# A change to a kernel

A Trainium2 kernel in raw Bass. Each change is traced through the code before it is run; then its result is given, and at the end why.

## The inputs

The reference program's inputs, by name, type and shape:

~~~text
x: float32 [8, 128, 512]
ctx_4096: float32 [8, 128, 512]
mask_BxSxS2_bk0: bool [8, 128, 128]
mask_BxSxS2_ff0: float32 [8, 128, 128]
L0_xattn_position_bias: float32 [32, 128, 128]
L0_xattn_ln_weight: float32 [512]
L0_xattn_w_q: float32 [4096, 512]
L0_xattn_w_k: float32 [4096, 512]
L0_xattn_w_v: float32 [4096, 512]
L0_xattn_w_out: float32 [512, 4096]
L0_ffn_W_org: float32 [512, 512]
L0_ffn_lora_down: float32 [8, 512, 64]
L0_ffn_lora_up: float32 [8, 64, 512]
L0_ffn_lora_keys: float32 [8, 128]
L0_ffn_Wq: float32 [128, 512]
L1_xattn_Wq: float32 [512, 512]
L1_xattn_Wk: float32 [512, 128]
L1_xattn_Wv: float32 [512, 128]
L1_xattn_Wo: float32 [512, 512]
L1_ffn_Wq: float32 [64, 512]
L1_ffn_Wr: float32 [48, 64]
L1_ffn_aux_keys: float32 [128, 64]
L1_ffn_aux_values: float32 [128, 512]
L1_ffn_Wvd: float32 [32, 512]
L1_ffn_Wvu: float32 [512, 32]
L1_ffn_Wu1: float32 [128, 512]
L1_ffn_bu1: float32 [128]
L1_ffn_Wu2: float32 [1, 128]
L1_ffn_bu2: float32 [1]
L1_ffn_gate_w1: float32 []
L1_ffn_gate_bias: float32 []
L1_ffn_log_rel: float32 [128]
L2_xattn_conv_w: float32 [1, 2, 7]
L2_xattn_bn_gamma: float32 [1]
L2_xattn_bn_beta: float32 [1]
L2_ffn_W_base: float32 [512, 512]
L2_ffn_b_base: float32 [512]
L2_ffn_W_router: float32 [8, 512]
L2_ffn_lora_A: float32 [8, 16, 512]
L2_ffn_lora_B: float32 [8, 512, 16]
L3_xattn_wq: float32 [512, 4096]
L3_xattn_wk: float32 [512, 1024]
L3_xattn_wv: float32 [512, 1024]
L3_xattn_wo: float32 [4096, 512]
L3_ffn_route_w: float32 [8, 512]
L3_ffn_A: float32 [8, 16, 512]
L3_ffn_Bw: float32 [8, 512, 16]
~~~

## The kernel

This version passes the check below. Parts that the changes do not touch are left out, as marked.

~~~python
import numpy as np
import concourse.bass as bass
from concourse import mybir
from contextlib import ExitStack
F32 = mybir.dt.float32
F32R = mybir.dt.float32r
U8 = mybir.dt.uint8
ALU = mybir.AluOpType
ACT = mybir.ActivationFunctionType
AX = mybir.AxisListType
P = 128
B = 8
D = 512
DC = D // P
T = B * P
BH = B // 2
HALF = BH * P
# ... lines 18 to 20 left out
def wait(eng, sem, value):
    if not (isinstance(value, int) and value <= 0):
        eng.wait_ge(sem, value)
def product(pe, out, lhs, rhs, start, stop):
    if len(lhs) == 1:
        return pe.matmul(out, lhs[0], rhs[0], start=start, stop=stop)
    pe.matmul(out, lhs[0], rhs[0], start=start, stop=False)
    pe.matmul(out, lhs[0], rhs[1], start=False, stop=False)
    return pe.matmul(out, lhs[1], rhs[0], start=False, stop=stop)
def as_f32(ap):
    return ap.bitcast(F32)
class Core:
    def __init__(self, nc, ctx):
        self.nc, self.ctx = nc, ctx
        self.held = []
        self.x = self.sb(ctx, "x", [P, B, D])
        self.ident = self.sb(ctx, "ident", [P, P])
        self.neg_half = self.sb(ctx, "neg_half", [P, B])
        self.stats = self.sb(ctx, "stats", [P, B, 6])
        self.mv = self.sb(ctx, "mv", [P, B, 2])
# ... lines 41 to 47 stand in the diff
        self.var_done = self.sem("var_done")
        self.rstd_done = self.sem("rstd_done")
# ... lines 50 to 55 left out
    def hold_first(self, ctx):
        self.cin = self.pair(ctx, "ctx", [P, DC, T])
    def hold_kv(self, ctx):
        self.l1_wkv = self.pair(ctx, "l1_wkv", [P, DC, 2 * P])
        self.l1_kv_split = self.sem("l1_kv_split")
    def hold_second(self, ctx):
        self.cin2 = self.pair(ctx, "ctx2", [P, DC, T])
        self.ctx2_split = self.sem("ctx2_split")
    def statistics(self, dve, b):
        dve.bn_stats(self.stats[:, b, :], self.x[:, b, :]).then_inc(self.stats_done, 1)
    def sb(self, ctx, name, shape, dt=F32):
        return ctx.enter_context(self.nc.sbuf_tensor(name, shape, dt))
    def pair(self, ctx, name, shape):
        return (self.sb(ctx, name + "_hi", shape, F32R), self.sb(ctx, name + "_lo", shape, F32R))
    def sem(self, name):
        handle = self.nc.alloc_semaphore(name=name)
        self.held.append(handle)
        return handle
# ... lines 74 to 78 left out
def norm_stage(core, xn, xt, loads, act_first=None, pool_then=None, act_then=None, dve_then=None):
    nc, n, n_split = core.nc, core.norms, core.split_norms
    core.norms += 1
    split = isinstance(xt, tuple)
    core.split_norms += split
    with nc.Block() as block:
# ... lines 85 to 88 left out
        def _(dve):
# ... lines 90 to 95 left out
            for b in range(B):
                dve.tensor_scalar(xn[:, b, :], core.x[:, b, :], core.mv[:, b, 0:1], core.rstd[:, b:b + 1],
# ... lines 98 to 151 left out
def l0_attention(core, dram):
    nc, x, bank = core.nc, core.x, core.bank
    with ExitStack() as ctx:
        sb = lambda name, shape, dt=F32: core.sb(ctx, "l0x_" + name, shape, dt)
        pair = lambda name, shape: core.pair(ctx, "l0x_" + name, shape)
        sem = lambda name: core.sem("l0x_" + name)
        qin = pair("qin", [P, DC, T])
        cin = core.cin
        w_qk = [pair("w_qk0", [P, 2, DC, P]), pair("w_qk1", [P, 2, DC, P])]
        w_v = pair("w_v", [P, DC, 2 * P])
        w_o = pair("w_o", [P, 2, D])
# ... lines 163 to 166 left out
        probs_t = sb("probs_t", [P, B, P])
# ... lines 168 to 170 left out
        top, row_sum, inv_sum = sb("top", [P, B]), sb("row_sum", [P, B]), sb("inv_sum", [P, B])
        idle = sb("idle", [P, 1])
        work, top8 = sb("work", [P, TPT, P]), sb("top8", [P, TPT, 8])
        var2, r2, shift = sb("var2", [P, B]), sb("r2", [P, B]), sb("shift", [P, B])
# ... lines 175 to 182 left out
        probs = [sb("probs0", [P, B, P]), sb("probs1", [P, B, P])]
# ... lines 184 to 199 left out
        exp_done, sum_ok, inv_done, probs_ready = sem("exp_done"), sem("sum_ok"), sem("inv_done"), sem("probs_ready")
        t_full, t_act, t_dve = sem("t_full"), sem("t_act"), sem("t_dve")
# ... lines 202 to 215 left out
        def turns(body, eng):
            body(0, True, False)
            with eng.Fori(1, N - 1) as t:
                body(t, False, False)
            body(N - 1, False, True)
        with nc.Block() as block:
            @block.sync
            def _(sp):
# ... lines 224 to 252 left out
                def turn(t, first, last):
# ... lines 254 to 277 left out
                def split_low(i, raw, w, hi, ready):
                    f = flat4 if len(raw.shape) == 4 else flat
                    pool.wait_ge(hi, i + 1)
                    pool.tensor_tensor(f(w[1]), f(raw), as_f32(f(w[0])), ALU.subtract).then_inc(ready, 1)
# ... lines 282 to 371 left out
                def scores(h, needed):
                    pe.wait_ge(ring_drained, needed)
                    wait(pe, scores_read, 2 * h)
                    for half in range(2):
                        for y in range(BH):
                            t = slice((half * BH + y) * P, (half * BH + y + 1) * P)
                            mm = product(pe, bank[4 + half][:, y * P:(y + 1) * P], [q[:, t]], [k[:, t]], True, True)
                        mm.then_inc(scores_full, 1)
                def transpose_probs(h, j):
                    pe.wait_ge(probs_ready, h + 1)
                    wait(pe, h_drained, 2 * h)
                    for half in range(2):
                        for y in range(BH):
                            mm = pe.transpose(bank[6 + half][:, y * P:(y + 1) * P], probs[j][:, half * BH + y, :],
                                              core.ident[:, :])
                        mm.then_inc(t_full, 1)
                def weigh_values(h, v, j):
                    for half in range(2):
                        pe.wait_ge((t_act, t_dve)[half], h + 1)
                        for y in range(BH):
                            b = half * BH + y
                            mm = product(pe, bank[6 + half][:, y * P:(y + 1) * P], [v[:, b, j * P:(j + 1) * P]],
                                         [probs_t[:, b, :]], True, True)
                        mm.then_inc(h_full, 1)
                def project_out(i, at):
                    pe.wait_ge(o_ready, i + 1)
                    pe.wait_ge(h_drained, 4 * i + 4)
                    for b in range(B):
                        wait(pe, ring_drained, at + b - 3)
                        for j in range(2):
                            mm = product(pe, bank[b % 4][:, :], [heads[s][:, j, b * P:(b + 1) * P] for s in range(2)],
                                         [w_o[s][:, j, :] for s in range(2)], j == 0, j == 1)
                        mm.then_inc(ring_full, 1)
# ... lines 405 to 479 left out
                def copy_probs(h):
                    act.wait_ge(t_full, 2 * h + 1)
                    act.activation(probs_t[:, 0:BH, :], bank[6][:, :].rearrange("p (b n) -> p b n", b=BH), ACT.Copy
                                   ).then_inc(t_act, 1)
# ... lines 484 to 543 left out
            def _(dve):
# ... lines 545 to 572 left out
                def copy_probs(h):
                    dve.wait_ge(t_full, 2 * h + 2)
                    dve.tensor_copy(probs_t[:, BH:B, :], bank[7][:, :].rearrange("p (b n) -> p b n", b=BH)
                                    ).then_inc(t_dve, 1)
# ... lines 577 to 582 left out
                def add_out(at, b):
                    dve.wait_ge(ring_full, at + b + 1)
                    dve.tensor_tensor(x[:, b, :], x[:, b, :], bank[b % 4][:, :], ALU.add).then_inc(ring_drained, 1)
# ... lines 586 to 684 left out
                def turn(t, first, last):
# ... lines 686 to 703 left out
def l0_ffn(core, dram):
    nc, x, bank = core.nc, core.x, core.bank
    E, R, EC = 8, 64, 4
    with ExitStack() as ctx:
        sb = lambda name, shape, dt=F32: core.sb(ctx, "l0f_" + name, shape, dt)
        sem = lambda name: core.sem("l0f_" + name)
        pair = lambda name, shape: core.pair(ctx, "l0f_" + name, shape)
        xn, xt = sb("xn", [P, B, D]), pair("xt", [P, DC, T])
        w_q, keys = pair("w_q", [P, DC, P]), sb("keys", [P, E])
# ... lines 713 to 717 left out
        top, total, inv = sb("top", [B, 1]), sb("total", [B, 1]), sb("inv", [B, 1])
# ... lines 719 to 752 left out
        scores_full, top_done, exp_done, inv_done = sem("scores_full"), sem("top_done"), sem("exp_done"), sem("inv_done")
# ... lines 754 to 756 left out
        scale = 1.0 / float(np.sqrt(P))
        with nc.Block() as block:
# ... lines 759 to 819 left out
            def _(act):
# ... lines 821 to 823 left out
                act.activation(query[:, :], query_parts[:, :], ACT.Copy, scale=1.0 / P).then_inc(query_done, 1)
                act.wait_ge(top_done, 1)
                act.activation(exps[:, :], bank[3][0:B, 0:E], ACT.Exp, bias=top[:, :], scale=scale,
                               accum_out=total[:, :]).then_inc(exp_done, 1)
# ... lines 828 to 830 left out
            def _(dve):
                for half in range(2):
                    dve.wait_ge(query_full, half + 1)
                    dve.tensor_reduce(query_parts[:, half * BH:(half + 1) * BH],
                                      bank[half][:, :].rearrange("p (b t) -> p b t", b=BH), AX.X, ALU.add
                                      ).then_inc(parts_done, 1)
                dve.wait_ge(scores_full, 1)
                dve.tensor_reduce(top[:, :], bank[3][0:B, 0:E], AX.X, ALU.max).then_inc(raw_done, 1)
                dve.wait_ge(raw_done, 1)
                dve.tensor_scalar(top[:, :], top[:, :], -scale, None, ALU.mult).then_inc(top_done, 1)
                dve.wait_ge(exp_done, 1)
                dve.reciprocal(inv[:, :], total[:, :]).then_inc(inv_done, 1)
                dve.wait_ge(inv_done, 1)
                dve.tensor_scalar(coef, exps[:, :].rearrange("b (e o) -> b e o", o=1).to_broadcast([B, E, R]),
                                  inv[:, 0:1], None, ALU.mult).then_inc(coef_done, 1)
# ... lines 846 to 849 left out
                for n in range(8):
                    j, half = n // 2, n % 2
                    dve.wait_ge(ring_full, n + 1)
                    dve.tensor_tensor(h[0][:, j, half * HALF:(half + 1) * HALF].rearrange("p (b t) -> p b t", b=BH),
                                      bank[4 + n % 4][:, :].rearrange("p (b t) -> p b t", b=BH),
                                      coef_t[:, j, half * BH:(half + 1) * BH].rearrange("p (b o) -> p b o", o=1)
                                      .to_broadcast([P, BH, P]), ALU.mult).then_inc(h_hi, 1)
                    dve.wait_ge(h_hi, n + 1)
                    for y in range(BH):
                        b = half * BH + y
                        last = dve.scalar_tensor_tensor(
                            h[1][:, j, b * P:(b + 1) * P], bank[4 + n % 4][:, y * P:(y + 1) * P], coef_t[:, j, b:b + 1],
                            as_f32(h[0][:, j, b * P:(b + 1) * P]), ALU.mult, ALU.subtract)
                    last.then_inc(ring_drained, 1)
                for b in range(B):
                    dve.wait_ge(ring_full, 8 + b + 1)
                    dve.tensor_tensor(x[:, b, :], x[:, b, :], bank[4 + b % 4][:, :], ALU.add).then_inc(ring_drained, 1)
                    dve.wait_ge(ring_drained, 8 + b + 1)
# ... lines 868 to 875 stand in the diff
    core.norms += 1
    with ExitStack() as ctx:
# ... lines 878 to 915 stand in the diff
                sp.dma_start(raw[:, :, :], dram["L1x_wq"]).then_inc(raw_loaded, 16)
                sp.wait_ge(w_ready, 1)
                sp.wait_ge(raw_loaded, 16)
# ... lines 919 to 925 stand in the diff
                                   pattern=[[-HD, KV]], channel_multiplier=1).then_inc(made, 1)
# ... lines 927 to 981 stand in the diff
                    mm.then_inc(core.xt_full, 1)
                pe.wait_ge(w_ready, 1)
                for half in range(2):
                    pe.wait_ge(core.xt_copied, B * n_norm + (half + 1) * BH)
                    for g in range(G):
                        for c in range(DC):
# ... lines 988 to 1061 stand in the diff
                act.activation(w_q[0][:, :, :], raw[:, :, :], ACT.Copy).then_inc(w_hi, 1)
# ... lines 1063 to 1068 stand in the diff
                                   bank[xt_bank(b)][:, :].rearrange("p (c t) -> p c t", c=DC), ACT.Copy).then_inc(xt_hi, 1)
                act.wait_ge(raw_loaded, 32)
                act.activation(w_o[0][:, :, :], raw[:, :, :], ACT.Copy).then_inc(w_hi, 1)
# ... lines 1072 to 1102 stand in the diff
                dve.wait_ge(core.mv_done, B * (n_norm + 1))
                dve.tensor_scalar_add(core.var_eps[:, :], core.mv[:, :, 1], EPS).then_inc(core.var_done, 1)
                for half in range(2):
                    dve.wait_ge(kt_hi, half + 1)
                    dve.tensor_tensor(kt[1][:, half_of(half)], bank[half][:, :], as_f32(kt[0][:, half_of(half)]),
                                      ALU.subtract).then_inc(kt_done, 1)
                dve.wait_ge(core.rstd_done, n_norm + 1)
# ... lines 1110 to 1120 stand in the diff
                                      bank[xt_bank(b)][:, :].rearrange("p (c t) -> p c t", c=DC),
                                      as_f32(xt[0][:, :, b * P:(b + 1) * P]), ALU.subtract).then_inc(core.xt_copied, 1)
# ... lines 1123 to 1187 stand in the diff
    TAU_LOW, TAU_HIGH, EARLY_EXIT = 0.5, 2.0, 0.05
    TAKEN = -3e38
    GELU = float(np.sqrt(2.0 / np.pi))
    with ExitStack() as ctx:
        sb = lambda name, shape, dt=F32: core.sb(ctx, "l1f_" + name, shape, dt)
        sem = lambda name: core.sem("l1f_" + name)
        xn, xt = sb("xn", [P, B, D]), sb("xt", [P, DC, T])
        w_q, w_r, keys = sb("w_q", [P, DC, BOT]), sb("w_r", [BOT, RD]), sb("keys", [BOT, SLOTS])
# ... lines 1196 to 1199 left out
        ones = sb("ones", [P, P])
# ... lines 1201 to 1204 left out
        top8, top, total = sb("top8", [P, B, TOPK]), sb("top", [P, B]), sb("total", [P, B])
# ... lines 1206 to 1208 left out
        names = (("L1f_wq", w_q), ("L1f_wr", w_r), ("L1f_keys", keys), ("L1f_values", values), ("L1f_wvd", w_vd),
                 ("L1f_wvu", w_vu), ("L1f_wu1", w_u1), ("L1f_wu2", w_u2), ("L1f_consts", consts), ("L1f_log_rel", log_rel))
        def loads(sp):
            for name, t in names:
                sp.dma_start(t[tuple(slice(None) for _ in t.shape)], dram[name]).then_inc(loaded, 16)
        norm_stage(core, xn, xt, loads)
        small_full, small_done, table_full, table_done = (sem("small_full"), sem("small_done"), sem("table_full"),
                                                          sem("table_done"))
        q_full, q_done, rq_full, rq_done = sem("q_full"), sem("q_done"), sem("rq_full"), sem("rq_done")
# ... lines 1218 to 1221 left out
        attn_step, top_done, exp_done = sem("attn_step"), sem("top_done"), sem("exp_done")
        t_full, t_done, aux_full, aux_read = sem("t_full"), sem("t_done"), sem("aux_full"), sem("aux_read")
# ... lines 1224 to 1227 left out
        with nc.Block() as block:
            @block.gpsimd
            def _(pool):
                pool.memset(ones[:, :], 1.0).then_inc(ones_done, 1)
                for b in range(B):
                    pool.tensor_tensor(x[:, b, :], x[:, b, :], xn[:, b, :], ALU.add).then_inc(y_added, 1)
# ... lines 1234 to 1398 left out
def l2_attention(core, dram):
    nc, x, bank = core.nc, core.x, core.bank
# ... lines 1401 to 1404 left out
    with ExitStack() as ctx:
        sb = lambda name, shape, dt=F32: core.sb(ctx, "l2x_" + name, shape, dt)
        sem = lambda name: core.sem("l2x_" + name)
        xn, xt = sb("xn", [P, B, D]), sb("xt", [P, DC, T])
# ... lines 1409 to 1416 left out
        small_loaded, made, const_done = sem("small_loaded"), sem("made"), sem("const_done")
# ... lines 1418 to 1574 left out
def routed_ffn(core, dram, name, top_k, softmax, base, scaling, out=None):
    nc, x, bank = core.nc, core.x, core.bank
    E, R = 8, 16
    with ExitStack() as ctx:
        sb = lambda n, shape, dt=F32: core.sb(ctx, name + "_" + n, shape, dt)
        sem = lambda n: core.sem(name + "_" + n)
        xn, xt = sb("xn", [P, B, D]), sb("xt", [P, DC, T])
        w_a, w_b = sb("w_a", [P, DC, P + E]), sb("w_b", [P, D])
        p, wide, wide2 = sb("p", [P, B, E]), sb("wide", [P, B, E, E]), sb("wide2", [P, B, E, E])
        before = sb("before", [P, 1, E, E])
        red, rank, weight = sb("red", [P, B]), sb("rank", [P, B, E]), sb("weight", [P, B, E])
        h, ht = sb("h", [P, B, E, R]), sb("ht", [P, T])
        loaded, base_loaded, made, before_done = sem("loaded"), sem("base_loaded"), sem("made"), sem("before_done")
# ... lines 1588 to 1600 left out
        a_full, a_read, step, exp_in, exp_out = sem("a_full"), sem("a_read"), sem("step"), sem("exp_in"), sem("exp_out")
        h_done, t_full, t_done, o_full, o_read, biased = (sem("h_done"), sem("t_full"), sem("t_done"), sem("o_full"),
                                                          sem("o_read"), sem("biased"))
# ... lines 1604 to 1730 left out
    nc, x, bank = core.nc, core.x, core.bank
    GROUPS, G = 8, 4
    HP = P // 2
    SCALE = 1.0 / float(np.sqrt(P))
    with ExitStack() as ctx:
        sb = lambda name, shape, dt=F32: core.sb(ctx, "l3x_" + name, shape, dt)
        pair = lambda name, shape: core.pair(ctx, "l3x_" + name, shape)
        sem = lambda name: core.sem("l3x_" + name)
        qin, cin = pair("qin", [P, DC, T]), core.cin2
        raw_kv, raw_q, raw_o = sb("raw_kv", [P, 2, DC, P]), sb("raw_q", [P, 2, DC, P]), sb("raw_o", [P, 2, D])
        w_kv = pair("w_kv", [P, 2, DC, P])
        w_q = [pair("w_q0", [P, 2, DC, P]), pair("w_q1", [P, 2, DC, P])]
        w_o = pair("w_o", [P, 2, D])
        kv_loaded, kv_hi, kv_ready = sem("kv_loaded"), sem("kv_hi"), sem("kv_ready")
        q_loaded, q_hi, q_ready = sem("q_loaded"), sem("q_hi"), sem("q_ready")
# ... lines 1746 to 1765 left out
        k, vt, v = sb("k", [P, T]), sb("vt", [P, T]), sb("v", [P, B, P])
# ... lines 1767 to 1769 left out
        probs = [sb("probs0", [P, B, P]), sb("probs1", [P, B, P])]
        probs_t = sb("probs_t", [P, B, P])
        heads = [pair("heads01", [P, 2, T]), pair("heads23", [P, 2, T])]
        mask = sb("mask", [P, B, P])
        top, row_sum, inv_sum = sb("top", [P, B]), sb("row_sum", [P, B]), sb("inv_sum", [P, B])
# ... lines 1775 to 1780 left out
        exp_done, inv_done, probs_ready = sem("exp_done"), sem("inv_done"), sem("probs_ready")
        t_full, t_act, t_dve = sem("t_full"), sem("t_act"), sem("t_dve")
        v_full, v_act, v_dve = sem("v_full"), sem("v_act"), sem("v_dve")
# ... lines 1784 to 1795 left out
        def turns(body, eng):
            body(0, True, False)
            with eng.Fori(1, N - 1) as g:
                body(g, False, False)
            body(N - 1, False, True)
# ... lines 1801 to 1813 left out
                def turn(g, first, last):
                    load_o(2 * g)
                    if not last:
                        sp.wait_ge(kv_ready, g + 1)
                        sp.dma_start(raw_kv[:, :, :, :], dram["L3_kv"][g + 1, :, :, :, :]).then_inc(kv_loaded, 16)
                        load_q(2 * g + 2, g + 1, 0)
                    load_o(2 * g + 1)
                    if not last:
                        load_q(2 * g + 3, g + 1, 1)
# ... lines 1823 to 1827 left out
                def split_low(n, raw, w, hi, ready):
                    f = flat4 if len(raw.shape) == 4 else flat
                    pool.wait_ge(hi, n + 1)
                    pool.tensor_tensor(f(w[1]), f(raw), as_f32(f(w[0])), ALU.subtract).then_inc(ready, 1)
# ... lines 1832 to 1889 left out
                def transpose_probs(h, j):
                    pe.wait_ge(probs_ready, h + 1)
                    wait(pe, h_drained, 2 * h)
                    for half in range(2):
                        for y in range(BH):
                            mm = pe.transpose(bank[6 + half][:, y * P:(y + 1) * P], probs[j % 2][:, half * BH + y, :],
                                              core.ident[:, :])
                        mm.then_inc(t_full, 1)
                def weigh_values(h):
                    for half in range(2):
                        pe.wait_ge((t_act, t_dve)[half], h + 1)
                        for y in range(BH):
                            b = half * BH + y
                            mm = product(pe, bank[6 + half][:, y * P:(y + 1) * P], [v[:, b, :]], [probs_t[:, b, :]],
                                         True, True)
                        mm.then_inc(h_full, 1)
# ... lines 1906 to 1969 left out
                def copy_probs(h):
                    act.wait_ge(t_full, 2 * h + 1)
                    act.activation(probs_t[:, 0:BH, :], bank[6][:, :].rearrange("p (b n) -> p b n", b=BH), ACT.Copy
                                   ).then_inc(t_act, 1)
# ... lines 1974 to 2043 left out
                def copy_probs(h):
                    dve.wait_ge(t_full, 2 * h + 2)
                    dve.tensor_copy(probs_t[:, BH:B, :], bank[7][:, :].rearrange("p (b n) -> p b n", b=BH)
                                    ).then_inc(t_dve, 1)
# ... lines 2048 to 2054 left out
                def add_out(at, batches, first_bank, final=False):
                    for n, b in enumerate(batches):
                        dve.wait_ge(ring_full, at + n + 1)
                        dve.tensor_tensor(x[:, b, :], x[:, b, :], bank[(first_bank + n) % 4][:, :], ALU.add
                                          ).then_inc(ring_drained, 1)
                        if final:
                            dve.wait_ge(ring_drained, at + n + 1)
                            core.statistics(dve, b)
# ... lines 2063 to 2104 left out
    ctx = ExitStack()
    with ctx:
        core = Core(nc, ctx)
# ... lines 2108 to 2181 left out
~~~

## The check

Each version is built for the chip and then run in the instruction-level simulator with its race detector on. The run must end, and the outputs must be finite and agree with the reference within bounds. A version can fail by a data race, a semaphore race, a deadlock, NaN or inf, wrong values, a read of memory that it has not written, or a refusal by the build. The simulator fills memory that was never written with NaN and refuses most reads of bytes that still belong to an earlier tile.

## Change 1, to the kernel above

~~~diff
--- before.py
+++ after.py
@@ -41,7 +41,8 @@
         self.var_eps = self.sb(ctx, "var_eps", [P, B])
         self.rstd = self.sb(ctx, "rstd", [P, B])
         self.crucial = self.sb(ctx, "crucial", [P, DC * B, P], U8)
-        self.bank = [ctx.enter_context(nc.psum_tensor(f"bank{n}", [P, 512], F32)) for n in range(8)]
+        self.psum = ctx.enter_context(nc.psum_tensor("bank", [P, 8, 512], F32))
+        self.bank = [self.psum[:, n, :] for n in range(8)]
         self.const_ready = self.sem("const_ready")
         self.stats_done = self.sem("stats_done")
         self.mv_done = self.sem("mv_done")
@@ -868,8 +869,11 @@
                     core.statistics(dve, b)
 L1_GROUPS, L1_QUERIES, L1_DIM = 8, 4, 16
 def l1_attention(core, dram):
-    nc, x, bank = core.nc, core.x, core.bank
+    nc, x, bank, psum = core.nc, core.x, core.bank, core.psum
     KV, G, HD = L1_GROUPS, L1_QUERIES, L1_DIM
+    ROWS, COLS = 64, 32
+    ROW_TILES, COL_TILES = P // ROWS, P // COLS
+    UNITS = B * G
     SCALE = 1.0 / float(np.sqrt(HD))
     w_kv = core.l1_wkv
     n_norm = core.norms
@@ -878,38 +882,36 @@
         sb = lambda name, shape, dt=F32: core.sb(ctx, "l1x_" + name, shape, dt)
         pair = lambda name, shape: core.pair(ctx, "l1x_" + name, shape)
         sem = lambda name: core.sem("l1x_" + name)
-        xn, xt = sb("xn", [P, B, D]), pair("xt", [P, DC, T])
+        xn = sb("xn", [P, B, D])
         w_q, w_o = pair("w_q", [P, DC, D]), pair("w_o", [P, G, D])
         raw = sb("raw", [P, DC, D])
         raw_loaded, w_hi, w_ready = sem("raw_loaded"), sem("w_hi"), sem("w_ready")
         q = core.cin
-        kt = pair("kt", [P, T])
-        v = sb("v", [P, B, KV, HD + 1])
-        same = sb("same", [P, KV])
-        kd = [pair(f"kd{j}", [P, KV, P]) for j in range(2)]
-        qb = [pair(f"qb{j}", [P, G, P]) for j in range(2)]
+        kd = pair("kd", [P, BH, T])
+        v = sb("v", [P, B, KV, COLS])
+        ones = sb("ones", [P, 2, COLS])
+        same, select = sb("same", [P, KV]), sb("select", [P, BH])
         top = [sb(f"top{n}", [P, KV]) for n in range(2)]
+        with ExitStack() as early:
+            xt, kt = core.pair(early, "l1x_xt", [P, DC, T]), core.pair(early, "l1x_kt", [P, T])
+            vt = core.sb(early, "l1x_vt", [P, T])
+        probs_t = [sb(f"probs_t{n}", [P, KV, G, P]) for n in range(2)]
         probs = [sb(f"probs{n}", [P, KV, P]) for n in range(2)]
-        probs_t = [sb(f"probs_t{n}", [P, KV, P]) for n in range(2)]
-        inv = sb("inv", [P, KV])
-        a, at = sb("a", [P, G, KV, HD]), pair("at", [P, G, P])
-        made, same_ready, ones_ready = sem("made"), sem("same_ready"), sem("ones_ready")
-        kt_full, kt_hi, kt_done, v_full, v_done = (sem("kt_full"), sem("kt_hi"), sem("kt_done"), sem("v_full"),
-                                                   sem("v_done"))
+        inv, a, at = sb("inv", [P, G, P]), sb("a", [P, G, P]), pair("at", [P, G, P])
+        made, same_ready, select_ready = sem("made"), sem("same_ready"), sem("select_ready")
+        filled, ones_ready = sem("filled"), sem("ones_ready")
+        kt_full, kt_hi, kt_done, kd_done = sem("kt_full"), sem("kt_hi"), sem("kt_done"), sem("kd_done")
+        vt_full, vt_done, v_full, v_done = sem("vt_full"), sem("vt_done"), sem("v_full"), sem("v_done")
         xt_hi, q_full, q_hi, q_done = sem("xt_hi"), sem("q_full"), sem("q_hi"), sem("q_done")
-        batch_ready = sem("batch_ready")
         s_full, top_done, shifted, exp_done = sem("s_full"), sem("top_done"), sem("shifted"), sem("exp_done")
-        t_full, t_done, a_full, inv_done, a_done = (sem("t_full"), sem("t_done"), sem("a_full"), sem("inv_done"),
-                                                    sem("a_done"))
-        at_full, at_hi, at_done, o_full, o_done = (sem("at_full"), sem("at_hi"), sem("at_done"), sem("o_full"),
-                                                   sem("o_done"))
+        t_full, t_done = sem("t_full"), sem("t_done")
+        sums_full, a_full, inv_done, a_done = sem("sums_full"), sem("a_full"), sem("inv_done"), sem("a_done")
+        at_hi, at_done, o_full, o_done = sem("at_hi"), sem("at_done"), sem("o_full"), sem("o_done")
         xt_bank = lambda b: (b + BH) % B
         q_bank = lambda half, g: bank[xt_bank(half * BH + g)]
         half_of = lambda half: slice(half * HALF, (half + 1) * HALF)
-        def turns(body, eng):
-            body(0, True)
-            with eng.Fori(1, B // 2) as t:
-                body(t, False)
+        def score_banks(u):
+            return psum[:, 2 * (u % 2):2 * (u % 2) + 2, :].rearrange("p r (m k) -> p (r m) k", m=BH)
         with nc.Block() as block:
             @block.sync
             def _(sp):
@@ -919,7 +921,6 @@
                 sp.dma_start(raw[:, :, :], dram["L1x_wo"]).then_inc(raw_loaded, 16)
             @block.gpsimd
             def _(pool):
-                pool.memset(v[:, :, :, :], 1.0).then_inc(ones_ready, 1)
                 pool.memset(same[:, :], 1.0).then_inc(made, 1)
                 pool.wait_ge(made, 1)
                 pool.affine_select(out=same[:, :], in_=same[:, :], compare_op=ALU.is_ge, fill=0.0, base=0,
@@ -927,55 +928,50 @@
                 pool.wait_ge(made, 2)
                 pool.affine_select(out=same[:, :], in_=same[:, :], compare_op=ALU.is_ge, fill=0.0, base=HD - 1,
                                    pattern=[[HD, KV]], channel_multiplier=-1).then_inc(same_ready, 1)
+                pool.wait_ge(same_ready, 1)
+                pool.tensor_tensor(select[:, :], same[:, 0:BH], same[:, BH:KV], ALU.add).then_inc(select_ready, 1)
                 pool.wait_ge(core.var_done, n_norm + 1)
                 pool.tensor_tensor(core.rstd[:, :], core.var_eps[:, :], core.neg_half[:, :], ALU.pow
                                    ).then_inc(core.rstd_done, 1)
-                for n, w in enumerate((w_q, w_o)):
+                def split_low(n, w):
                     pool.wait_ge(w_hi, n + 1)
                     pool.tensor_tensor(w[1][:, :, :], raw[:, :, :], as_f32(w[0][:, :, :]), ALU.subtract
                                        ).then_inc(w_ready, 1)
-                pool.wait_ge(same_ready, 1)
-                pool.wait_ge(kt_done, 2)
-                def prepare(b, j):
-                    wait(pool, s_full, G * (b - 1))
-                    tokens = bass.ds(b * P, P)
+                split_low(0, w_q)
+                pool.memset(v[:, :, :, :], 0.0).then_inc(filled, 1)
+                pool.memset(ones[:, :, :], 0.0).then_inc(filled, 1)
+                pool.wait_ge(select_ready, 1)
+                for half in range(2):
+                    pool.wait_ge(kt_done, half + 1)
                     for s in range(2):
-                        pool.tensor_tensor(kd[j][s][:, :, :],
-                                           as_f32(kt[s][:, tokens]).rearrange("p (o k) -> p o k", o=1)
-                                           .to_broadcast([P, KV, P]),
-                                           same[:, :].rearrange("p (n o) -> p n o", o=1).to_broadcast([P, KV, P]),
-                                           ALU.mult)
-                    if isinstance(b, int):
-                        pool.wait_ge(q_done, G if b == 0 else 2 * G)
-                    for s in range(2):
-                        last = pool.tensor_copy(qb[j][s][:, :, :], as_f32(q[s][:, :, tokens]))
-                    last.then_inc(batch_ready, 1)
-                def turn(t, first):
-                    prepare(2 * t, 0)
-                    prepare(2 * t + 1, 1)
-                turns(turn, pool)
+                        pool.tensor_tensor(kd[s][:, :, half_of(half)],
+                                           as_f32(kt[s][:, half_of(half)]).rearrange("p (o k) -> p o k", o=1)
+                                           .to_broadcast([P, BH, HALF]),
+                                           select[:, :].rearrange("p (s o) -> p s o", o=1).to_broadcast([P, BH, HALF]),
+                                           ALU.mult).then_inc(kd_done, 1)
+                pool.wait_ge(filled, 2)
+                for m in range(2):
+                    pool.memset(ones[:, m, m * HD:(m + 1) * HD], 1.0).then_inc(ones_ready, 1)
+                split_low(1, w_o)
+                for b in range(B):
+                    pool.wait_ge(at_hi, b + 1)
+                    pool.tensor_tensor(at[1][:, :, :], a[:, :, :], as_f32(at[0][:, :, :]), ALU.subtract
+                                       ).then_inc(at_done, 1)
             @block.tensor
             def _(pe):
                 pe.wait_ge(core.l1_kv_split, 1)
-                for half in range(2):
-                    for c in range(DC):
-                        mm = product(pe, bank[half][:, :], [w_kv[s][:, c, 0:P] for s in range(2)],
-                                     [core.cin[s][:, c, half_of(half)] for s in range(2)], c == 0, c == DC - 1)
-                    mm.then_inc(kt_full, 1)
-                for half in range(2):
-                    for y in range(BH):
-                        b = half * BH + y
+                for n, done in enumerate((kt_full, vt_full)):
+                    for half in range(2):
                         for c in range(DC):
-                            mm = product(pe, bank[2 + half][:, y * P:(y + 1) * P],
-                                         [core.cin[s][:, c, b * P:(b + 1) * P] for s in range(2)],
-                                         [w_kv[s][:, c, P:2 * P] for s in range(2)], c == 0, c == DC - 1)
-                    mm.then_inc(v_full, 1)
+                            mm = product(pe, bank[2 * n + half][:, :], [w_kv[s][:, c, n * P:(n + 1) * P] for s in range(2)],
+                                         [core.cin[s][:, c, half_of(half)] for s in range(2)], c == 0, c == DC - 1)
+                        mm.then_inc(done, 1)
                 for b in range(B):
                     pe.wait_ge(core.xn_done, B * n_norm + b + 1)
                     if b == BH:
                         pe.wait_ge(kt_done, 2)
                     if b == BH + 2:
-                        pe.wait_ge(v_done, 2)
+                        pe.wait_ge(vt_done, 2)
                     for c in range(DC):
                         mm = pe.transpose(bank[xt_bank(b)][:, c * P:(c + 1) * P], xn[:, b, c * P:(c + 1) * P],
                                           core.ident[:, :])
@@ -988,74 +984,71 @@
                             mm = product(pe, q_bank(half, g)[:, :], [w_q[s][:, c, g * P:(g + 1) * P] for s in range(2)],
                                          [xt[s][:, c, half_of(half)] for s in range(2)], c == 0, c == DC - 1)
                         mm.then_inc(q_full, 1)
-                def scores(b, j, g):
-                    wait(pe, shifted, G * b + g - 1)
-                    if g == 0:
-                        pe.wait_ge(batch_ready, b + 1)
-                    for n in range(2):
-                        mm = product(pe, bank[2 * (g % 2) + n][:, :], [qb[j][s][:, g, :] for s in range(2)],
-                                     [kd[j][s][:, n * BH:(n + 1) * BH, :].rearrange("p n k -> p (n k)") for s in range(2)],
-                                     True, True)
+                pe.wait_ge(q_done, G)
+                pe.wait_ge(vt_done, 2)
+                for half in range(2):
+                    for y in range(BH):
+                        b = half * BH + y
+                        mm = pe.transpose(bank[4 + half][:, y * P:(y + 1) * P], vt[:, b * P:(b + 1) * P], core.ident[:, :])
+                    mm.then_inc(v_full, 1)
+                def scores(u):
+                    b, g = u // G, u % G
+                    tokens = slice(b * P, (b + 1) * P)
+                    wait(pe, shifted, u - 1)
+                    for n, (ql, kl) in enumerate(((0, 0), (1, 0), (0, 1))):
+                        for r in range(ROW_TILES):
+                            rows = slice(r * ROWS, (r + 1) * ROWS)
+                            mm = pe.matmul(bank[2 * (u % 2) + r][:, :].rearrange("p (m k) -> p m k", m=BH),
+                                           q[ql][rows, g, tokens], kd[kl][rows, :, tokens], start=n == 0, stop=n == 2)
                     mm.then_inc(s_full, 1)
-                def transpose_probs(b, g):
-                    pe.wait_ge(exp_done, G * b + g + 1)
-                    wait(pe, t_done, 2 * (G * b + g))
+                def transpose_probs(u):
+                    pe.wait_ge(exp_done, u + 1)
+                    wait(pe, t_done, u)
                     for m in range(KV):
-                        mm = pe.transpose(bank[4 + m // BH][:, (m % BH) * P:(m % BH + 1) * P], probs[g % 2][:, m, :],
+                        mm = pe.transpose(bank[4 + m // BH][:, (m % BH) * P:(m % BH + 1) * P], probs[u % 2][:, m, :],
                                           core.ident[:, :])
-                        if m % BH == BH - 1:
-                            mm.then_inc(t_full, 1)
-                def weigh_values(b, g):
-                    wait(pe, a_done, G * b + g)
-                    for m in range(KV):
-                        if m % BH == 0:
-                            pe.wait_ge(t_done, 2 * (G * b + g) + m // BH + 1)
-                        mm = product(pe, bank[6][:, m * (HD + 1):(m + 1) * (HD + 1)], [probs_t[g % 2][:, m, :]],
-                                     [v[:, bass.ds(b, 1), m, :].rearrange("p o d -> p (o d)")], True, True)
-                    mm.then_inc(a_full, 1)
-                def transpose_result(b):
-                    pe.wait_ge(a_done, G * b + G)
+                    mm.then_inc(t_full, 1)
+                def weigh(b, bk, weights, full):
+                    pe.wait_ge(t_done, G * b + G)
+                    for m in range(2):
+                        for j in range(COL_TILES):
+                            n = 2 * j + m
+                            mm = pe.matmul(bank[bk][j * COLS:(j + 1) * COLS, :].rearrange("p (g t) -> p g t", g=G),
+                                           weights(n), probs_t[b % 2][:, n, :, :], start=m == 0, stop=m == 1)
+                    mm.then_inc(full, 1)
+                def add_up(b):
                     wait(pe, o_done, b)
-                    for g in range(G):
-                        mm = pe.transpose(bank[7][:, g * P:(g + 1) * P], a[:, g, :, :].rearrange("p n d -> p (n d)"),
-                                          core.ident[:, :])
-                    mm.then_inc(at_full, 1)
+                    weigh(b, 7, lambda n: ones[:, n % 2, :], sums_full)
+                def weigh_values(b):
+                    wait(pe, a_done, b)
+                    weigh(b, 6, lambda n: v[:, b, n, :], a_full)
                 def project_out(b):
+                    pe.wait_ge(inv_done, b + 1)
                     pe.wait_ge(at_done, b + 1)
                     for g in range(G):
                         mm = product(pe, bank[7][:, :], [at[s][:, g, :] for s in range(2)],
                                      [w_o[s][:, g, :] for s in range(2)], g == 0, g == G - 1)
                     mm.then_inc(o_full, 1)
-                def batch(b, j, first):
-                    scores(b, j, 0)
-                    if not first:
-                        weigh_values(b - 1, 2)
-                        transpose_probs(b - 1, 3)
-                    scores(b, j, 1)
-                    if not first:
-                        weigh_values(b - 1, 3)
-                    transpose_probs(b, 0)
-                    scores(b, j, 2)
-                    if not first:
-                        transpose_result(b - 1)
-                    weigh_values(b, 0)
-                    transpose_probs(b, 1)
-                    scores(b, j, 3)
-                    if not first:
-                        project_out(b - 1)
-                    weigh_values(b, 1)
-                    transpose_probs(b, 2)
-                def turn(t, first):
-                    batch(2 * t, 0, first)
-                    batch(2 * t + 1, 1, False)
                 pe.wait_ge(q_done, 2 * G)
+                pe.wait_ge(kd_done, 4)
+                scores(0)
+                scores(1)
+                pe.wait_ge(v_done, 4)
                 pe.wait_ge(w_ready, 2)
-                turns(turn, pe)
-                weigh_values(B - 1, 2)
-                transpose_probs(B - 1, 3)
-                weigh_values(B - 1, 3)
-                transpose_result(B - 1)
-                project_out(B - 1)
+                pe.wait_ge(ones_ready, 2)
+                for u in range(2, UNITS + 8):
+                    if u < UNITS:
+                        scores(u)
+                    if u - 2 < UNITS:
+                        transpose_probs(u - 2)
+                    b, phase = (u - 6) // G, (u - 6) % G
+                    if 0 <= b < B:
+                        if phase == 0:
+                            add_up(b)
+                        if phase == 1:
+                            weigh_values(b)
+                        if phase == 3:
+                            project_out(b)
             @block.scalar
             def _(act):
                 act.wait_ge(raw_loaded, 16)
@@ -1063,6 +1056,9 @@
                 for half in range(2):
                     act.wait_ge(kt_full, half + 1)
                     act.activation(kt[0][:, half_of(half)], bank[half][:, :], ACT.Copy).then_inc(kt_hi, 1)
+                for half in range(2):
+                    act.wait_ge(vt_full, half + 1)
+                    act.activation(vt[:, half_of(half)], bank[2 + half][:, :], ACT.Copy).then_inc(vt_done, 1)
                 for b in range(B):
                     act.wait_ge(core.xt_full, B * n_norm + b + 1)
                     act.activation(xt[0][:, :, b * P:(b + 1) * P],
@@ -1072,31 +1068,30 @@
                 for half in range(2):
                     for g in range(G):
                         act.wait_ge(q_full, half * G + g + 1)
-                        act.activation(q[0][:, g, half_of(half)], q_bank(half, g)[:, :], ACT.Copy).then_inc(q_hi, 1)
-                def batch(b, first):
-                    for g in range(G):
-                        act.wait_ge(shifted, G * b + g + 1)
-                        act.activation(probs[g % 2][:, :, :], probs[g % 2][:, :, :], ACT.Exp, scale=SCALE
-                                       ).then_inc(exp_done, 1)
-                        if g == 1 and not first:
-                            result_high(b - 1)
-                        for n in range(2):
-                            act.wait_ge(t_full, 2 * (G * b + g) + n + 1)
-                            act.activation(probs_t[g % 2][:, n * BH:(n + 1) * BH, :],
-                                           bank[4 + n][:, :].rearrange("p (m k) -> p m k", m=BH), ACT.Copy
-                                           ).then_inc(t_done, 1)
+                        act.activation(q[0][:, g, half_of(half)], q_bank(half, g)[:, :], ACT.Copy, scale=SCALE
+                                       ).then_inc(q_hi, 1)
+                def copy_probs(u):
+                    b, g = u // G, u % G
+                    act.wait_ge(t_full, u + 1)
+                    wait(act, sums_full, b - 1)
+                    wait(act, a_full, b - 1)
+                    act.activation(probs_t[b % 2][:, :, g, :], psum[:, 4:6, :].rearrange("p h (m k) -> p (h m) k", m=BH),
+                                   ACT.Copy).then_inc(t_done, 1)
                 def result_high(b):
-                    act.wait_ge(at_full, b + 1)
-                    act.activation(at[0][:, :, :], bank[7][:, :].rearrange("p (g t) -> p g t", g=G), ACT.Copy
-                                   ).then_inc(at_hi, 1)
-                def turn(t, first):
-                    batch(2 * t, first)
-                    batch(2 * t + 1, False)
-                turns(turn, act)
-                result_high(B - 1)
+                    act.wait_ge(a_done, b + 1)
+                    wait(act, o_full, b)
+                    act.activation(at[0][:, :, :], a[:, :, :], ACT.Copy).then_inc(at_hi, 1)
+                for u in range(UNITS + 7):
+                    if u < UNITS:
+                        act.wait_ge(shifted, u + 1)
+                        wait(act, t_full, u - 1)
+                        act.activation(probs[u % 2][:, :, :], probs[u % 2][:, :, :], ACT.Exp).then_inc(exp_done, 1)
+                    if 1 <= u <= UNITS:
+                        copy_probs(u - 1)
+                    if u >= 6 and (u - 6) % G == 0:
+                        result_high((u - 6) // G)
             @block.vector
             def _(dve):
-                wide = lambda t: t[:, :].rearrange("p (n o) -> p n o", o=1)
                 dve.wait_ge(core.stats_done, B * (n_norm + 1))
                 for b in range(B):
                     dve.bn_aggr(core.mv[:, b, :], core.stats[:, b, :]).then_inc(core.mv_done, 1)
@@ -1110,11 +1105,6 @@
                 for b in range(B):
                     dve.tensor_scalar(xn[:, b, :], core.x[:, b, :], core.mv[:, b, 0:1], core.rstd[:, b:b + 1],
                                       ALU.subtract, ALU.mult).then_inc(core.xn_done, 1)
-                dve.wait_ge(ones_ready, 1)
-                for half in range(2):
-                    dve.wait_ge(v_full, half + 1)
-                    dve.tensor_copy(v[:, half * BH:(half + 1) * BH, :, 0:HD],
-                                    bank[2 + half][:, :].rearrange("p (b n d) -> p b n d", b=BH, n=KV)).then_inc(v_done, 1)
                 for b in range(B):
                     dve.wait_ge(xt_hi, b + 1)
                     dve.tensor_tensor(xt[1][:, :, b * P:(b + 1) * P],
@@ -1123,65 +1113,55 @@
                 for half in range(2):
                     for g in range(G):
                         dve.wait_ge(q_hi, half * G + g + 1)
-                        dve.tensor_tensor(q[1][:, g, half_of(half)], q_bank(half, g)[:, :],
-                                          as_f32(q[0][:, g, half_of(half)]), ALU.subtract).then_inc(q_done, 1)
-                def shift(b, g):
-                    s = bank[2 * (g % 2):2 * (g % 2) + 2]
-                    dve.wait_ge(s_full, G * b + g + 1)
-                    wait(dve, shifted, G * b + g - 1)
-                    for n in range(2):
-                        dve.tensor_reduce(top[g % 2][:, n * BH:(n + 1) * BH], s[n][:, :].rearrange("p (m k) -> p m k", m=BH),
-                                          AX.X, ALU.max).then_inc(top_done, 1)
-                    wait(dve, t_full, 2 * (G * b + g - 1))
-                    for n in range(2):
-                        dve.wait_ge(top_done, 2 * (G * b + g) + n + 1)
-                        last = dve.tensor_tensor(
-                            probs[g % 2][:, n * BH:(n + 1) * BH, :], s[n][:, :].rearrange("p (m k) -> p m k", m=BH),
-                            wide(top[g % 2])[:, n * BH:(n + 1) * BH, :].to_broadcast([P, BH, P]), ALU.subtract)
-                    last.then_inc(shifted, 1)
-                def divide(b, g):
-                    bk = bank[6][:, 0:KV * (HD + 1)].rearrange("p (n d) -> p n d", d=HD + 1)
-                    dve.wait_ge(a_full, G * b + g + 1)
-                    dve.reciprocal(inv[:, :], bk[:, :, HD]).then_inc(inv_done, 1)
-                    dve.wait_ge(inv_done, G * b + g + 1)
-                    dve.tensor_tensor(a[:, g, :, :], bk[:, :, 0:HD], wide(inv).to_broadcast([P, KV, HD]), ALU.mult
+                        dve.scalar_tensor_tensor(q[1][:, g, half_of(half)], q_bank(half, g)[:, :], SCALE,
+                                                 as_f32(q[0][:, g, half_of(half)]), ALU.mult, ALU.subtract
+                                                 ).then_inc(q_done, 1)
+                def padded_values(half):
+                    dve.wait_ge(v_full, half + 1)
+                    for m in range(2):
+                        dve.tensor_copy(
+                            v[:, half * BH:(half + 1) * BH, :, :].rearrange("p b (r m) d -> p b r m d", m=2)
+                            [:, :, :, m, m * HD:(m + 1) * HD],
+                            bank[4 + half][:, :].rearrange("p (b r m d) -> p b r m d", b=BH, r=KV // 2, m=2)[:, :, :, m, :]
+                        ).then_inc(v_done, 1)
+                def shift(u):
+                    wait(dve, exp_done, u - 1)
+                    dve.wait_ge(s_full, u + 1)
+                    dve.tensor_reduce(top[u % 2][:, :], score_banks(u), AX.X, ALU.max).then_inc(top_done, 1)
+                    wait(dve, t_full, u - 1)
+                    dve.wait_ge(top_done, u + 1)
+                    dve.tensor_tensor(probs[u % 2][:, :, :], score_banks(u),
+                                      top[u % 2][:, :].rearrange("p (n o) -> p n o", o=1).to_broadcast([P, KV, P]),
+                                      ALU.subtract).then_inc(shifted, 1)
+                def invert(b):
+                    dve.wait_ge(sums_full, b + 1)
+                    wait(dve, a_done, b)
+                    dve.reciprocal(inv[:, :, :], bank[7][:, :].rearrange("p (g t) -> p g t", g=G)).then_inc(inv_done, 1)
+                def divide(b):
+                    dve.wait_ge(a_full, b + 1)
+                    dve.wait_ge(inv_done, b + 1)
+                    wait(dve, at_done, b)
+                    dve.tensor_tensor(a[:, :, :], bank[6][:, :].rearrange("p (g t) -> p g t", g=G), inv[:, :, :], ALU.mult
                                       ).then_inc(a_done, 1)
-                def result_low(b):
-                    dve.wait_ge(at_hi, b + 1)
-                    dve.tensor_tensor(at[1][:, :, :], bank[7][:, :].rearrange("p (g t) -> p g t", g=G),
-                                      as_f32(at[0][:, :, :]), ALU.subtract).then_inc(at_done, 1)
                 def add_out(b):
                     dve.wait_ge(o_full, b + 1)
-                    xb = x[:, bass.ds(b, 1), :].rearrange("p o d -> p (o d)")
-                    dve.tensor_tensor(xb, xb, bank[7][:, :], ALU.add).then_inc(o_done, 1)
-                def batch(b, first):
-                    shift(b, 0)
-                    if not first:
-                        divide(b - 1, 2)
-                    shift(b, 1)
-                    if not first:
-                        divide(b - 1, 3)
-                    shift(b, 2)
-                    if not first:
-                        result_low(b - 1)
-                    divide(b, 0)
-                    shift(b, 3)
-                    divide(b, 1)
-                    if not first:
-                        add_out(b - 1)
-                def turn(t, first):
-                    batch(2 * t, first)
-                    batch(2 * t + 1, False)
-                turns(turn, dve)
-                dve.wait_ge(o_done, B - 1)
-                for b in range(B - 1):
+                    dve.tensor_tensor(x[:, b, :], x[:, b, :], bank[7][:, :], ALU.add).then_inc(o_done, 1)
+                    dve.wait_ge(o_done, b + 1)
                     core.statistics(dve, b)
-                divide(B - 1, 2)
-                divide(B - 1, 3)
-                result_low(B - 1)
-                add_out(B - 1)
-                dve.wait_ge(o_done, B)
-                core.statistics(dve, B - 1)
+                dve.wait_ge(filled, 2)
+                padded_values(0)
+                padded_values(1)
+                for u in range(UNITS + 8):
+                    if u < UNITS:
+                        shift(u)
+                    b, phase = (u - 5) // G, (u - 5) % G
+                    if 0 <= b < B:
+                        if phase == 0:
+                            invert(b)
+                        if phase == 1:
+                            divide(b)
+                        if phase == 3:
+                            add_out(b)
 def l1_ffn(core, dram):
     nc, x, bank = core.nc, core.x, core.bank
     BOT, RD, SLOTS, TOPK, VB = 64, 48, P, 8, 32
~~~

### Trace

1. The hunks, in diff order.
 - `Core`: eight `bankN` tensors become one `psum` [P, 8, 512], and `bank[n]` is the view `psum[:, n, :]`.
 - `l1_attention` constants: ROWS=64, COLS=32, UNITS=32.
 - Buffers: `kd` [P, 4, T] pair, `v` padded to 32 columns, `ones`, `select`. `xt`, `kt` and `vt` sit in an `early` stack closed before `probs_t`, `probs`, `inv`, `a` and `at` are allocated.
 - Semaphores: `select_ready`, `filled`, `kd_done`, `vt_full`, `vt_done` and `sums_full` are new; `batch_ready` and `at_full` go.
 - Pool: zero fills, `select`, all of `kd` once, `ones`, low half of `at`.
 - PE: `vt` by projection then transposes to banks 4/5; row-tiled scores in banks 0-3; column-tiled `weigh` in banks 6/7.
 - ACT: `vt` copy, SCALE moved to `q`, one `copy_probs` per unit, `result_high`.
 - DVE: `padded_values`, two-bank `shift`, `invert`, `divide`, `add_out` with statistics.

2. PSUM view. 8 × 512 × 4 = 16 KiB, the whole PSUM, and each `bank[n]` is one 2 KiB bank. Slicing a slice is already done on rearranged operands in the old `shift`, so `bank[3][0:B, 0:E]` has the same form. `score_banks(u)` merges r (step 512) with m (step 128, count 4): one step of 128, giving [P, 8, 128]. The Trainium skill says in its advanced-details page that one instruction may read several PSUM banks on trn2.

3. Space. Old, in KiB: xt 32, kt 8, kd 16, qb 8, v 4.25, probs 8, probs_t 8, a 2, at 4: about 90. New: kd 32, v 8, ones 0.25, then the larger of the early 44 and the later 48: about 88. Nothing grows.

4. Does the overlay race? By size in order, `probs_t` (32 KiB) lands on `xt`, `probs` (8) on `kt`, `inv` and `a` (4) on `vt`, and `at` beyond.
 - `shift(0)` writes `probs[0]` after `s_full` 1, and PE issued `scores(0)` after `pe.wait_ge(kd_done, 4)`, so pool's reads of `kt` are finished.
 - `copy_probs(0)` follows `t_full` 1; PE had waited `q_done` 2G, so every Q matmul had read `xt`.
 - `invert(0)` is on DVE, which had waited `v_full` 2: the `vt` transposes are complete.

5. Preamble banks. kt uses 0/1 and vt 2/3. xt transposes for b=0..3 use 4..7; b=4 waits `kt_done` 2; b=6 waits `vt_done` 2. Q half 0 uses 4..7 after four `xt_copied`, half 1 uses 0..3 after eight. The vt transposes into 4/5 wait `q_done` G, whose four increments are the half-0 drains. `scores(0)` and `scores(1)` write 0..3 after `q_done` 8, and the first `transpose_probs` writes 4/5 after `v_done` 4 (two halves × two m). Every reuse has its drain.

6. `q = core.cin` is overwritten by ACT while PE once read `cin` for vt. ACT waits `vt_full` 2 and later `q_full`, both after those matmuls. Ordered.

7. Are the masks right? `same[p, n]` is 1 for p in 16n..16n+15. `select[:, s]` adds heads s and s+4. Row tile r covers partitions 64r..64r+63, so only head 4r+s survives there. The result lands in bank 2(u%2)+r, column block s: head index 4r+s after the merge. Contraction over 64 rows is therefore exact. Terms (0,0), (1,0), (0,1) are hi·hi, lo·hi, hi·lo, with start on the first and stop on the third.

8. Row tiles of one tiling mode that write one bank and quadrant unordered would collide. Here r=0 and r=1 write different banks. The single `s_full` sits on the last matmul; the TensorE page states that concurrent tile matmuls complete in program order, so it covers both.

9. Column tiles in `weigh`: four writes per m into partitions 32j..32j+31 of one bank, `start` at m=0. Would a later `start` wipe an earlier tile's bits? The PSUM page limits clearing to the bank × the written quadrants, and each j is its own quadrant, so m=1 adds onto its own m=0. Different column tiles may share a bank. Output starts 0/32/64/96 are legal; operands are plain F32, so the forced full col_grp named for float32r does not arise.

10. Values. Output row 32j+16m+d is 16n+d for n=2j+m. `padded_values` writes columns 16m..16m+15 of head 2r+m, the rest zero. `ones[:, m]` matches. Each row of bank 7 holds its head's sum, at least 1 because the maximum is subtracted, so the reciprocal is finite. `a` is already [head·dim, g, token], the form `w_o` takes, so the removed result transpose is not missed. SCALE is 0.25: `q[0]` is scaled by ACT, `q[1]` is bank·SCALE − `q[0]`; the Exp drops its scale. Consistent.

11. First writes. `v` and `ones` are zeroed (`filled` 2) before DVE copies and before pool writes 1.0; PE waits `ones_ready` 2 and `v_done` 4. `select` waits `same_ready`; `kd` waits `select_ready` and `kt_done`. `at[1]` follows `at_hi`. No unwritten bytes are read.

12. Slot reuse in the loop. `shift(u)` waits `exp_done` u−1 (`top`) and `t_full` u−1 (`probs`). `scores(u)` waits `shifted` u−1. `transpose_probs(u)` waits `t_done` u. `copy_probs` at u=8 (b=2) waits `sums_full` 1 and `a_full` 1, so batch 0's readers of `probs_t[0]` are finished. `add_up(b)` waits `o_done` b for bank 7, `weigh_values(b)` waits `a_done` b for bank 6, `project_out` waits `inv_done` b+1. `divide(b)` waits `at_done` b; `result_high(b)` waits `o_full` b.

13. Deadlock, first batch. DVE u=5: `shift(5)` then `invert(0)` needs `sums_full` 1. PE u=6 needs `shifted` 5, `exp_done` 5, `t_done` 4: all available. DVE u=6: `shift(6)` then `divide(0)` needs `a_full` 1; PE u=7 needs `shifted` 6, `exp_done` 6, `t_done` 5. ACT u=6 does exp(6), copy 5, then `result_high(0)` on `a_done` 1. DVE u=8: `add_out(0)` needs PE u=9, that is `shifted` 8, `exp_done` 8, `t_done` 7 and `at_done` 1: all reachable without shift(9).

14. Middle and last. PE u=10: `add_up(1)` needs `o_done` 1, given at DVE u=8. For b=7, PE runs `add_up` at 34, values at 35, projection at 37; DVE at 33, 34, 36; ACT `result_high` at 34. All ranges (40, 40, 39) reach them. In the preamble, pool gives `rstd` before waiting on `w_hi`, and SP's second load follows `w_ready` 1, so no cycle.

15. Every new semaphore has one incrementing engine, and statistics follow `o_done` b+1 on DVE. The riskiest new access is ACT's write of `probs_t` over the dead `xt`, closed by `pe.wait_ge(q_done, 2 * G)` before `scores(0)`. The column-tile starts come next, closed by the quadrant rule. The remaining doubt is whether the build takes a handle after its stack closes, and the two tile shapes; no printed line refuses them. The forecast is a pass.

Verdict before the run: it passes the check (chance of passing: 77 in 100).

### Result

The version deadlocked.

~~~text
DeadlockException: Deadlock detected!
simulate(): machine quiescent with 5 timeline(s) still parked — deadlock:
  The program has branches, so an instruction said to be still to come may never run.
  Core 0: ACT is stuck at I-6164 (EventSemaphore, just before kernel.py:1083): l1x_a_done (Sem225) is 8 and must be >= 9. Everything found on this core that adds to it has run; DVE I-6500 (TensorTensor, kernel.py:1144) is the last in program order.
  Core 0: PL is stuck at I-6519 (EventSemaphore, just after kernel.py:958): barrier_Pool_Activation_PE_DVE_SP_gather (Sem96) is 3 and must be >= 4. ACT I-6510 (Drain, just after kernel.py:1083) would add 1, but comes 3 instructions after I-6164, where ACT is stuck; 48 more instructions would add to it.
  Core 0: DVE is stuck at I-6515 (EventSemaphore, just after kernel.py:66): barrier_Pool_Activation_PE_DVE_SP_release (Sem97) is 0 and must be >= 1. PL I-6520 (EventSemaphore) would add 4, but comes 1 instruction after I-6519, where PL is stuck; 12 more instructions would add to it.
  Core 0: PE is stuck at I-6513 (EventSemaphore, just after kernel.py:29): barrier_Pool_Activation_PE_DVE_SP_release (Sem97) is 0 and must be >= 1. PL I-6520 (EventSemaphore) would add 4, but comes 1 instruction after I-6519, where PL is stuck; 12 more instructions would add to it.
  Core 0: SP is stuck at I-6517 (EventSemaphore, just after kernel.py:921): barrier_Pool_Activation_PE_DVE_SP_release (Sem97) is 0 and must be >= 1. PL I-6520 (EventSemaphore) would add 4, but comes 1 instruction after I-6519, where PL is stuck; 12 more instructions would add to it.
~~~

## Trying a fix

ACT waits in `result_high` for `l1x_a_done` to reach 9, but it is 8 and nothing left would add to it. `divide` is its only source, and DVE calls it only under `0 <= b < B`: eight times. ACT's new loop, `for u in range(UNITS + 7)`, runs u from 0 to 38, and its guard `u >= 6 and (u - 6) % G == 0` has no upper bound. It holds at 6, 10, ..., 34 and also at 38, which calls `result_high(8)` and so waits for B + 1 = 9. Step 14 checked only that the range reaches 34. The other four engines stand at the block's barrier behind ACT. The repair must end ACT's calls at b = 7. A bound of `UNITS + 3` stops at 34, the last turn with work; `copy_probs` ends at 32. PE and DVE already bound b.

~~~diff
--- before.py
+++ after.py
@@ -1082,5 +1082,5 @@
                     wait(act, o_full, b)
                     act.activation(at[0][:, :, :], a[:, :, :], ACT.Copy).then_inc(at_hi, 1)
-                for u in range(UNITS + 7):
+                for u in range(UNITS + 3):
                     if u < UNITS:
                         act.wait_ge(shifted, u + 1)
~~~

ACT now makes 32 exponentials, 32 copies and eight calls of `result_high`, matching eight `divide`, eight low halves on Pool and eight projections. Turns 35 to 37 held no work, so nothing needed is lost, and no buffer or count changes. In the failing run the other engines had reached the barrier, so no earlier wait of theirs remains open. What is left is a later stage over the new PSUM view or a wrong value that the deadlock hid. Chance of passing: 90 in 100.

The patched version passed the check.

The run confirms the cause: with ACT's loop ended at u = 34 the deadlock is gone and no second fault showed in the check; the patched version was not run on a chip. The patch cures the fault, since the call for a ninth batch no longer exists. It gives up no overlap and no part of the change. Testing `0 <= b < B` before ACT's call, as PE and DVE do, would mend it too.

## Why change 1 failed

The rule comes from the code and the message: a wait that asks for more than all the increments of its semaphore can never be met. Before the change, one explicit `result_high(B - 1)` after `turns(turn, act)` ended the sequence, so the calls matched the batches.

A chip would hang too, by the code; the Trainium skill's hang-debugging page lists unsatisfiable semaphore waits as a usual cause.

The trace in hindsight. Step 14 went wrong: "All ranges (40, 40, 39) reach them." It checked only that each range was long enough for b = 7, and assumed that the passes after it do nothing. For PE and DVE that holds, since both test `if 0 <= b < B:`; ACT's condition has no such limit.

Counting the calls, nine, against the eight increments of `a_done` would have shown it before the run. In the passing kernel, `result_high(b - 1)` ran under `if g == 1 and not first` for seven batches, and the explicit last call made eight.

Step 13's first-batch order was not what failed: all eight batches were divided. Step 15's list of remaining doubts then left out ACT's drain passes.

To carry over. When a software pipeline is unrolled with drain passes, list every index at which each engine's stage fires up to the end of its range, and compare the highest count its waits ask for with all the increments that are made. Look first at a stage that lacks the upper bound its neighbours have.
